# Split and later W1 expert load on the sync queue, and an earlier slot on the vector engine for the low part of the transposed second-layernorm activations

A Trainium2 kernel in raw Bass, reviewed for correctness before it was run.

## The reference

~~~python
import numpy as np
import jax
import jax.numpy as jnp
def _softmax(x, axis=-1):
    return jax.nn.softmax(x, axis=axis)
def _gelu(x):
    return jax.nn.gelu(x, approximate=True)
def _silu(x):
    return jax.nn.silu(x)
def _sigmoid(x):
    return jax.nn.sigmoid(x)
def _layernorm(x, axis=-1, eps=1e-05):
    m = jnp.mean(x, axis=axis, keepdims=True)
    v = jnp.var(x, axis=axis, keepdims=True)
    return (x - m) / jnp.sqrt(v + eps)
def _scatter_add(tgt, idx, src, axis=0):
    return tgt.at[idx].add(src)
def _segment_sum(src, seg, n):
    return jax.ops.segment_sum(src, seg, n)
kernel_name = 'mk_xattn_ffn_d1_seqx_r8_addac0'
def setup_inputs(seed: int=0):
    np.random.seed(seed)
    _w = jnp.asarray
    def _rec_inputs():
        import jax
        import jax.numpy as jnp
        _rk = jax.random.key(seed)
        x = -0.0002928 + 1 * jax.random.normal(jax.random.fold_in(_rk, 1), (16, 256, 128), jnp.float32)
        _lenS = 256 - jax.random.randint(jax.random.fold_in(_rk, 7), (16,), 0, max(1, 256 // 4) + 1, jnp.int32)
        _lenS2 = 64 - jax.random.randint(jax.random.fold_in(_rk, 8), (16,), 0, max(1, 64 // 4) + 1, jnp.int32)
        _ctx_1024P = jax.random.normal(jax.random.fold_in(_rk, 11), (16, 16, 128), jnp.float32)
        _ctx_1024c = jax.random.dirichlet(jax.random.fold_in(_rk, 511), 0.3 * jnp.ones((16,), jnp.float32), (16, 64))
        _ctx_1024t = jnp.einsum('bsk,bkd->bsd', _ctx_1024c, _ctx_1024P)
        _ctx_1024t = _ctx_1024t * jax.lax.rsqrt(jnp.mean(jnp.square(_ctx_1024t)) + 1e-12) * 0.953939
        ctx_1024 = -1.39393e-06 + 0.999914 * (_ctx_1024t + 0.3 * jax.random.normal(jax.random.fold_in(_rk, 611), (16, 64, 128), jnp.float32))
        return (x, ctx_1024)
    x, ctx_1024 = _rec_inputs()
    def _L0_xattn_setup():
        import jax, jax.numpy as jnp
        import numpy as np
        EMBED_DIM = 128
        NUM_HEADS = 16
        HEAD_DIM = EMBED_DIM // NUM_HEADS
        B, NQ, K = (2, 256, 256)
        key = jax.random.key(seed)
        ks = jax.random.split(key, 11)
        s = 1.0 / np.sqrt(EMBED_DIM)
        return {'Q_input': jax.random.normal(ks[0], (B, NQ, EMBED_DIM), jnp.float32), 'K_input': jax.random.normal(ks[1], (B, K, EMBED_DIM), jnp.float32), 'V_input': jax.random.normal(ks[2], (B, K, EMBED_DIM), jnp.float32), 'Wq': jax.random.normal(ks[3], (EMBED_DIM, EMBED_DIM), jnp.float32) * s, 'bq': jnp.zeros((EMBED_DIM,), jnp.float32), 'Wk': jax.random.normal(ks[4], (EMBED_DIM, EMBED_DIM), jnp.float32) * s, 'bk': jnp.zeros((EMBED_DIM,), jnp.float32), 'Wv': jax.random.normal(ks[5], (EMBED_DIM, EMBED_DIM), jnp.float32) * s, 'bv': jnp.zeros((EMBED_DIM,), jnp.float32), 'Wo': jax.random.normal(ks[6], (EMBED_DIM, EMBED_DIM), jnp.float32) * s, 'bo': jnp.zeros((EMBED_DIM,), jnp.float32)}
    _L0_xattn_all = _L0_xattn_setup()
    _L0_xattn_in = {k: v for k, v in _L0_xattn_all.items() if k in ('Wq', 'bq', 'Wk', 'bk', 'Wv', 'bv', 'Wo', 'bo')}
    del _L0_xattn_all
    def _L0_ffn_setup():
        import jax, jax.numpy as jnp
        import numpy as np
        D_MODEL = 128
        D_FF = 512
        NUM_EXPERTS = 8
        B, N = (16, 128)
        key = jax.random.key(seed)
        ks = jax.random.split(key, 7)
        s_in = 1.0 / np.sqrt(D_MODEL)
        s_ff = 1.0 / np.sqrt(D_FF)
        return {'x': jax.random.normal(ks[0], (B, N, D_MODEL), dtype=jnp.float32), 'Wr': jax.random.uniform(ks[1], (D_MODEL, NUM_EXPERTS), jnp.float32, -s_in, s_in), 'br': jax.random.uniform(ks[2], (NUM_EXPERTS,), jnp.float32, -s_in, s_in), 'W1': jax.random.uniform(ks[3], (NUM_EXPERTS, D_MODEL, D_FF), jnp.float32, -s_in, s_in), 'b1': jax.random.uniform(ks[4], (NUM_EXPERTS, D_FF), jnp.float32, -s_in, s_in), 'W2': jax.random.uniform(ks[5], (NUM_EXPERTS, D_FF, D_MODEL), jnp.float32, -s_ff, s_ff), 'b2': jax.random.uniform(ks[6], (NUM_EXPERTS, D_MODEL), jnp.float32, -s_ff, s_ff)}
    _L0_ffn_all = _L0_ffn_setup()
    _L0_ffn_in = {k: v for k, v in _L0_ffn_all.items() if k in ('Wr', 'br', 'W1', 'b1', 'W2', 'b2')}
    del _L0_ffn_all
    return {'x': x, 'ctx_1024': ctx_1024, 'L0_xattn_Wq': _L0_xattn_in['Wq'], 'L0_xattn_bq': _L0_xattn_in['bq'], 'L0_xattn_Wk': _L0_xattn_in['Wk'], 'L0_xattn_bk': _L0_xattn_in['bk'], 'L0_xattn_Wv': _L0_xattn_in['Wv'], 'L0_xattn_bv': _L0_xattn_in['bv'], 'L0_xattn_Wo': _L0_xattn_in['Wo'], 'L0_xattn_bo': _L0_xattn_in['bo'], 'L0_ffn_Wr': _L0_ffn_in['Wr'], 'L0_ffn_br': _L0_ffn_in['br'], 'L0_ffn_W1': _L0_ffn_in['W1'], 'L0_ffn_b1': _L0_ffn_in['b1'], 'L0_ffn_W2': _L0_ffn_in['W2'], 'L0_ffn_b2': _L0_ffn_in['b2']}
def reference(x, ctx_1024, L0_xattn_Wq, L0_xattn_bq, L0_xattn_Wk, L0_xattn_bk, L0_xattn_Wv, L0_xattn_bv, L0_xattn_Wo, L0_xattn_bo, L0_ffn_Wr, L0_ffn_br, L0_ffn_W1, L0_ffn_b1, L0_ffn_W2, L0_ffn_b2):
    import jax
    import jax.numpy as jnp
    def _L0_xattn_ref(Q_input, K_input, V_input, Wq, bq, Wk, bk, Wv, bv, Wo, bo):
        import jax, jax.numpy as jnp
        import numpy as np
        EMBED_DIM = 128
        NUM_HEADS = 16
        HEAD_DIM = EMBED_DIM // NUM_HEADS
        B, NQ, K = (2, 256, 256)
        b, n_q, _ = Q_input.shape
        k = K_input.shape[1]
        Q = Q_input @ Wq.T + bq
        Kp = K_input @ Wk.T + bk
        V = V_input @ Wv.T + bv
        Q = Q.reshape(b, n_q, NUM_HEADS, HEAD_DIM).transpose(0, 2, 1, 3)
        Kp = Kp.reshape(b, k, NUM_HEADS, HEAD_DIM).transpose(0, 2, 1, 3)
        V = V.reshape(b, k, NUM_HEADS, HEAD_DIM).transpose(0, 2, 1, 3)
        scores = jnp.einsum('bhqd,bhkd->bhqk', Q, Kp) / jnp.sqrt(jnp.float32(HEAD_DIM))
        weights = jax.nn.softmax(scores, axis=-1)
        attn = jnp.einsum('bhqk,bhkd->bhqd', weights, V)
        attn = attn.transpose(0, 2, 1, 3).reshape(b, n_q, EMBED_DIM)
        return attn @ Wo.T + bo
    def _L0_ffn_ref(x, Wr, br, W1, b1, W2, b2):
        import jax, jax.numpy as jnp
        import numpy as np
        D_MODEL = 128
        D_FF = 512
        NUM_EXPERTS = 8
        B, N = (16, 128)
        scores = jnp.einsum('bh,he->be', x.mean(axis=1), Wr) + br
        top1 = jnp.argmax(scores, axis=-1)
        w1 = W1[top1]
        c1 = b1[top1]
        w2 = W2[top1]
        c2 = b2[top1]
        h = jax.nn.relu(jnp.einsum('bnh,bhf->bnf', x, w1) + c1[:, None, :])
        out = jnp.einsum('bnf,bfh->bnh', h, w2) + c2[:, None, :]
        return out
    x = x + _L0_xattn_ref(_layernorm(x, axis=-1), ctx_1024, ctx_1024, L0_xattn_Wq, L0_xattn_bq, L0_xattn_Wk, L0_xattn_bk, L0_xattn_Wv, L0_xattn_bv, L0_xattn_Wo, L0_xattn_bo)
    x = x + _L0_ffn_ref(_layernorm(x, axis=-1), L0_ffn_Wr, L0_ffn_br, L0_ffn_W1, L0_ffn_b1, L0_ffn_W2, L0_ffn_b2)
    return x
_drawn_inputs = setup_inputs
def setup_inputs(seed=0):
    import zlib
    import numpy as np
    out = dict(_drawn_inputs(seed))
    spreads = {'L0_xattn_bq': (0.0, 0.1),
     'L0_xattn_bk': (0.0, 0.8),
     'L0_xattn_bv': (0.0, 0.1),
     'L0_xattn_bo': (0.0, 0.1)}
    factors = {'L0_ffn_b1': 3.152}
    for name, (base, spread) in spreads.items():
        noise = np.random.default_rng([zlib.crc32(name.encode()), seed]).standard_normal(out[name].shape)
        drawn = base * np.exp(spread * noise) if base else spread * noise
        out[name] = jnp.asarray(drawn.astype(out[name].dtype))
    for name, factor in factors.items():
        out[name] = (out[name] * factor).astype(out[name].dtype)
    return out
~~~

## The kernel before

This version passed the check below.

Parts that the change does not touch are left out, as marked.

~~~python
import numpy as np
import concourse.bass as bass
from concourse import mybir
from contextlib import ExitStack
F32 = mybir.dt.float32
F32R = mybir.dt.float32r
U32 = mybir.dt.uint32
ALU = mybir.AluOpType
ACT = mybir.ActivationFunctionType
AX_X = mybir.AxisListType.X
P = 128
HEADS = 16
HG = 4
GROUPS = HEADS // HG
PARTS = 3
EPS = 1e-5
_WIDTHS = [("ident", P), ("wq_t", P), ("wk_t", P), ("wr", 8), ("bq_col", 1), ("bk_col", 1), ("k_mask", HG),
           ("v_mask", 64), ("head_sel", HEADS), ("wv_t", P), ("wo_t", P), ("bv_row", P), ("bo_row", P), ("br_row", 8)]
COL = {}
_at = 0
for _name, _w in _WIDTHS:
    COL[_name] = (_at, _at + _w)
    _at += _w
CONST_W = _at
FIRST_W = COL["wv_t"][0]
def xattn_moe_kernel(nc, x, ctx_t, consts, experts, out):
    B, TOK, D = x.shape
    KEYS = ctx_t.shape[2] // 2
    QT = TOK // P
    HD = D // HEADS
    FC = 4
    F = FC * P
    NE = experts.shape[0]
    GR = HG * HD
    SR = PARTS * GR
    MR = SR + HEADS
    GK = HG * KEYS
    PAIRS = HEADS // 2
    SCALE = 1.0 / float(np.sqrt(np.float32(HD)))
    assert D == P and QT == 2 and 2 * KEYS == P and SR == 96
    with ExitStack() as ctx:
        def sb(name, shape, dt=F32):
            return ctx.enter_context(nc.sbuf_tensor(name, shape, dt))
        def psum(name, shape):
            return ctx.enter_context(nc.psum_tensor(name, shape, F32))
        def sem(name):
            return ctx.enter_context(nc.semaphore(name))
# ... lines 48 to 81 left out
        xn2 = sb("xn2", [P, 2, QT, D])
        xn2_t = sb("xn2_t", [P, 2, 2, TOK], F32R)
        w1_all = sb("w1_all", [P, NE, 2, F], F32R)
        w1_parts = sb("w1_parts", [P, 2, 2, F], F32R)
        tok_sum = sb("tok_sum", [P, 2])
        route = sb("route", [1, NE])
        route_top = sb("route_top", [1, 8])
        expert_id = sb("expert_id", [1, 2, 8], U32)
        EW = FC + F + D
        ew = sb("ew", [P, 2, EW])
        hid_t = sb("hid_t", [P, FC, TOK])
        y_sb = sb("y_sb", [P, 2, QT, D])
        ps_max = [psum(f"ps_max{k}", [P, 512]) for k in range(2)]
        ps_pv = psum("ps_pv", [P, 2, TOK])
        ps_q = psum("ps_q", [P, 2, TOK])
        ps_o = psum("ps_o", [P, 2, TOK])
        ps_ring = [psum(f"ps_ring{k}", [P, 2, TOK]) for k in range(3)]
        def const(name):
            a, b = COL[name]
            return cst[:, a:b]
        def b1_of(par, c):
            return ew[:, par, c:c + 1]
        def w2_of(par, c):
            return ew[:, par, FC + c * D:FC + (c + 1) * D]
        def b2_of(par):
            return ew[:, par, FC + F:EW]
        XLOADS = [0, 1, 4, 10, B]
        FIRST_B = B // 4
        POOL_EXPERTS = NE - 3
        KPIECES = [(0, FIRST_B, ps_max[0]), (FIRST_B, 3 * FIRST_B, ps_max[1]), (3 * FIRST_B, B,
                                                              ps_ring[0].rearrange("p a t -> p (a t)"))]
        V_BANKS = [ps_o, ps_pv, ps_ring[1], ps_ring[2]]
        x_in = [sem(f"x_in{k}") for k in range(len(XLOADS) - 1)]
        cst_in = [sem(f"cst_in{k}") for k in range(2)]
        ctx_in = [sem(f"ctx_in{k}") for k in range(2)]
        w1_in = sem("w1_in")
        kstack_in = [sem(f"kstack_in{k}") for k in range(2)]
        qstack_in = [sem(f"qstack_in{k}") for k in range(2)]
        max_in = [sem(f"max_in{k}") for k in range(2)]
        up_in = [sem(f"up_in{k}") for k in range(2)]
        down_in = [sem(f"down_in{k}") for k in range(2)]
        y_out = [sem(f"y_out{k}") for k in range(2)]
        passed = [sem("sp_passed"), sem("dve_passed")]
        sel_done = sem("sel_done")
        khi_copied = sem("khi_copied")
        v_ready = sem("v_ready")
        st1_raw = sem("st1_raw")
        st1_done = sem("st1_done")
        max_done = sem("max_done")
        q_done = sem("q_done")
        inv_done = sem("inv_done")
        attn_done = sem("attn_done")
        x1_done = sem("x1_done")
        st2_raw = sem("st2_raw")
        st2_done = sem("st2_done")
        xn2_done = sem("xn2_done")
        xn2t_low = sem("xn2t_low")
        route_done = sem("route_done")
        top_done = sem("top_done")
        id_done = sem("id_done")
        y_done = sem("y_done")
        w1_low_too = sem("w1_low_too")
        khi_done = sem("khi_done")
        xn1_done = sem("xn1_done")
        xn1t_done = sem("xn1t_done")
        qhi_done = sem("qhi_done")
        qhi_copied = sem("qhi_copied")
        maxt_done = sem("maxt_done")
        hid_done = sem("hid_done")
        exp_done = sem("exp_done")
        xn2t_done = sem("xn2t_done")
        w1_high = sem("w1_high")
        k_proj = sem("k_proj")
# ... lines 155 to 164 left out
        logit_done = sem("logit_done")
        up_done = sem("up_done")
        down_done = sem("down_done")
        half_set = sem("half_set")
# ... lines 169 to 172 left out
        vdiag_done = sem("vdiag_done")
        xbo_done = sem("xbo_done")
        kdiag_done = sem("kdiag_done")
        x1b2_done = sem("x1b2_done")
        ve2_done = sem("ve2_done")
        rstd2_done = sem("rstd2_done")
        w1_low = sem("w1_low")
        LAST = B + 4
        def hold(engine, i):
            if not isinstance(i, int):
                engine.sem_inc(passed[engine is nc.vector], 1)
        def pipeline(engine, step, after_step=None):
            def peeled(t):
                step(0, t, lambda k: 0 <= t + k < B, lambda k: t + k)
                if after_step and t in after_step:
                    after_step[t]()
            for t in range(-3, 5):
                peeled(t)
            with engine.Fori(2, B // 2 - 2) as i:
                for j in (1, 2):
                    step(i, j, lambda k: True, lambda k: 4)
            for t in range(B - 3, LAST):
                peeled(t)
        block = ctx.enter_context(nc.Block())
        @block.sync
        def _(sp):
            def load_x(k):
                a, b = XLOADS[k], XLOADS[k + 1]
                sp.dma_start(x_sb[:, a:b], x[a:b].rearrange("b (p q) d -> p b q d", q=QT)).then_inc(x_in[k], 16)
            load_x(0)
            sp.dma_start(ctx_sb[:, 0:FIRST_B], ctx_t[0:FIRST_B].rearrange("b p k -> p b k")).then_inc(ctx_in[0], 16)
            load_x(1)
            load_x(2)
            load_x(3)
            sp.dma_start(w1_all[:, :, 1, :].bitcast(F32), experts[:, :, 0:F].rearrange("e p c -> p e c")).then_inc(w1_in, 16)
            def stack_k(b0, b1, pieces, landed):
                cols = slice(b0 * KEYS, b1 * KEYS)
                sp.wait_ge(khi_done, pieces)
                sp.wait_ge(khi_copied, 2 * pieces)
                for g in range(GROUPS):
                    sp.dma_start(k_stack[:, g, cols], k_parts[GR * g:GR * (g + 1), :, cols].bitcast(F32)
                                 ).then_inc(landed, 16)
            def step(i, j, has, age):
                if has(1):
                    n, u, par = 2 * i + j + 1, i + (j + 1) // 2, (j + 1) % 2
                    sp.wait_ge(q_done, n + 1)
                    sp.wait_ge(qhi_copied, n + 1)
                    hold(sp, i)
                    if age(1) >= 2:
                        sp.wait_ge(s_done, GROUPS * (n - 1))
                    for g in range(GROUPS):
                        sp.dma_start(q_stack[0:SR, par, g, :].bitcast(F32),
                                     q_parts[GR * g:GR * (g + 1), par].bitcast(F32)).then_inc(qstack_in[par], 16)
                if has(-4):
                    n, par = 2 * i + j - 4, (j - 4) % 2
                    sp.wait_ge(y_done, n + 1)
                    sp.dma_start(out[bass.ds(n, 1)].rearrange("b (p q) d -> p (b q d)", q=QT),
                                 y_sb[:, par].rearrange("p q d -> p (q d)")).then_inc(y_out[par], 16)
                if has(0):
                    n, par = 2 * i + j, j % 2
                    sp.wait_ge(maxt_done, n + 1)
                    sp.dma_start(q_stack[SR:MR, par].bitcast(F32),
                                 negmax_t[:, par, :].bitcast(F32).unsqueeze(1).to_broadcast([HEADS, GROUPS, TOK])
                                 ).then_inc(max_in[par], 16)
                if has(-2):
                    n, par = 2 * i + j - 2, (j - 2) % 2
                    if age(-2) == 0:
                        sp.wait_ge(w1_low, POOL_EXPERTS)
                        sp.wait_ge(w1_low_too, NE - POOL_EXPERTS)
                    sp.wait_ge(id_done, n + 1)
                    hold(sp, i)
                    if age(-2) >= 2:
                        sp.wait_ge(down_done, n - 1)
                        sp.wait_ge(x1b2_done, n - 1)
                        hold(sp, i)
                    e = sp.value_load(expert_id[0:1, par, 0:1], min_val=0, max_val=NE - 1)
                    sp.dma_start(w1_parts[:, par].rearrange("p a c -> p (a c)").bitcast(F32),
                                 w1_all[:, bass.ds(e, 1)].rearrange("p o a c -> p (o a c)").bitcast(F32)
                                 ).then_inc(up_in[par], 16)
                    sp.dma_start(ew[:, par], experts[bass.ds(e, 1), :, F:].rearrange("o p c -> p (o c)")
                                 ).then_inc(down_in[par], 16)
            pipeline(sp, step, {-2: lambda: stack_k(0, FIRST_B, 1, kstack_in[0]),
                                0: lambda: stack_k(FIRST_B, B, len(KPIECES), kstack_in[1])})
            for par in range(2):
                sp.wait_ge(y_out[par], 16 * (B // 2))
        @block.gpsimd
        def _(pool):
            nc.gpsimd.memset(minus_half[:], -0.5).then_inc(half_set, 1)
            nc.gpsimd.memset(eps_sb[:], EPS).then_inc(half_set, 1)
            nc.gpsimd.memset(minus_one[:], -1.0).then_inc(half_set, 1)
            def rsqrt(n, par, mv, ve, rstd, st_done, ve_done, rstd_done):
                pool.wait_ge(st_done, n + 1)
                nc.gpsimd.tensor_tensor(ve[:, par], mv[:, par, :, 1:2], eps_sb[:].unsqueeze(2), ALU.add
                                        ).then_inc(ve_done, 1)
                pool.wait_ge(ve_done, n + 1)
                nc.gpsimd.tensor_tensor(rstd[:, par], ve[:, par], minus_half[:].unsqueeze(2), ALU.pow
                                        ).then_inc(rstd_done, 1)
            def diag_k(i, j, age):
                n, par = 2 * i + j, j % 2
                if age == 0:
                    pool.wait_ge(kstack_in[0], 16 * GROUPS)
                if age >= 2:
                    pool.wait_ge(s_done, GROUPS * (n - 1))
                for g in range(GROUPS):
                    nc.gpsimd.tensor_tensor(
                        k_diag[0:SR, par, g * GK:(g + 1) * GK].rearrange("r (h k) -> r h k", h=HG),
                        k_stack[:, g, bass.ds(n * KEYS, KEYS)].unsqueeze(1).to_broadcast([SR, HG, KEYS]),
                        const("k_mask")[0:SR].unsqueeze(2).to_broadcast([SR, HG, KEYS]), ALU.mult
                    ).then_inc(kdiag_done, 1)
            def step(i, j, has, age):
                if has(-1):
                    n, par = 2 * i + j - 1, (j - 1) % 2
                    if age(-1) >= 2:
                        pool.wait_ge(x1_done, n - 1)
                    nc.gpsimd.tensor_tensor(x_bo[:, par], x_sb[:, bass.ds(n, 1)].rearrange("p o q d -> p (o q) d"),
                                            const("bo_row").unsqueeze(1).to_broadcast([P, QT, D]), ALU.add
                                            ).then_inc(xbo_done, 1)
# ... lines 290 to 319 left out
                    nc.gpsimd.tensor_tensor(x1_b2[:], x1[:, par],
                                            b2_of(par).unsqueeze(1).to_broadcast([P, QT, D]), ALU.add
                                            ).then_inc(x1b2_done, 1)
                if has(1) and age(1) != 1:
                    diag_k(i, j + 1, age(1))
            def constants_loaded():
                pool.wait_ge(cst_in[0], 16)
                pool.wait_ge(cst_in[1], 16)
            def low_w1(first, last):
                for e in range(first, last):
                    pool.wait_ge(w1_high, e + 1)
                    nc.gpsimd.tensor_tensor(w1_all[:, e, 1, :], w1_all[:, e, 1, :].bitcast(F32),
                                            w1_all[:, e, 0, :].bitcast(F32), ALU.subtract).then_inc(w1_low, 1)
            def after_two():
                low_w1(4, POOL_EXPERTS)
                pool.wait_ge(kstack_in[1], 16 * GROUPS)
            pool.wait_ge(half_set, 3)
            pipeline(pool, step, {-2: constants_loaded,
                                  0: lambda: low_w1(0, 2), 1: lambda: low_w1(2, 4), 2: after_two})
        @block.scalar
        def _(act):
            act.dma_start(cst[:, 0:FIRST_W], consts[:, 0:FIRST_W]).then_inc(cst_in[0], 16)
            act.dma_start(cst[:, FIRST_W:], consts[:, FIRST_W:]).then_inc(cst_in[1], 16)
            act.dma_start(ctx_sb[:, FIRST_B:], ctx_t[FIRST_B:].rearrange("b p k -> p b k")).then_inc(ctx_in[1], 16)
            act.wait_ge(half_set, 1)
            nc.scalar.activation(table_in[:], minus_half[:], ACT.Exp)
            def high_k(pieces):
                for c in pieces:
                    a, b, bank = KPIECES[c]
                    act.wait_ge(k_proj, c + 1)
                    nc.scalar.activation(k_parts[:, 0, a * KEYS:b * KEYS],
                                         bank[:, 0:(b - a) * KEYS], ACT.Identity,
                                         bias=const("bk_col")).then_inc(khi_done, 1)
            def high_w1(first, last):
                act.wait_ge(w1_in, 16)
                for e in range(first, last):
                    nc.scalar.copy(w1_all[:, e, 0, :], w1_all[:, e, 1, :].bitcast(F32)).then_inc(w1_high, 1)
            def exp_group(i, j, g):
                n = 2 * i + j
                act.wait_ge(s_done, GROUPS * n + g + 1)
                nc.scalar.activation(probs_t[:, 2 * g:2 * g + 2, :], ps_ring[(2 + g) % 3][:], ACT.Exp,
                                     scale=SCALE).then_inc(exp_done, 1)
            def relu(i, j, half):
                n, par = 2 * i + j, j % 2
                for c in (2 * half, 2 * half + 1):
                    act.wait_ge(up_done, 2 * n + half + 1)
                    nc.scalar.activation(hid_t[:, c, :], ps_ring[half][:, c % 2, :], ACT.Relu,
                                         bias=b1_of(par, c)).then_inc(hid_done, 1)
            def step(i, j, has, age):
                if has(-1):
                    if age(-1) >= 1:
                        act.wait_ge(pv_done, 2 * i + j - 1)
                    exp_group(i, j - 1, 0)
                if has(1):
                    n, u, par = 2 * i + j + 1, i + (j + 1) // 2, (j + 1) % 2
                    act.wait_ge(q_proj, n + 1)
                    if age(1) >= 2:
                        act.wait_ge(qstack_in[par], 16 * GROUPS * u)
                    nc.scalar.activation(q_parts[:, par, 0, :], ps_q[:, 1, :], ACT.Identity,
                                         bias=const("bq_col")).then_inc(qhi_done, 1)
                    act.wait_ge(qhi_done, n + 1)
                    nc.scalar.copy(q_parts[:, par, 2, :], q_parts[:, par, 0, :].bitcast(F32)).then_inc(qhi_copied, 1)
                if has(-1):
                    for g in range(1, GROUPS):
                        exp_group(i, j - 1, g)
                if has(-2):
                    n, par = 2 * i + j - 2, (j - 2) % 2
                    act.wait_ge(tr2_done, n + 1)
                    if age(-2) >= 2:
                        act.wait_ge(up_done, 2 * (n - 1))
                        act.wait_ge(logit_done, n - 1)
                    nc.scalar.activation(xn2_t[:, par, 0, :], ps_o[:, 1, :], ACT.Identity,
                                         accum_out=tok_sum[:, par:par + 1]).then_inc(xn2t_done, 1)
                if has(2):
                    n, par = 2 * i + j + 2, j % 2
                    act.wait_ge(shift1_done, n + 1)
                    if age(2) >= 2:
                        act.wait_ge(tr1_done, n - 1)
                    for q in range(QT):
                        nc.scalar.activation(xn1[:, par, q, :],
# ... lines 400 to 402 left out
                if has(0):
                    n, u, par = 2 * i + j, i + j // 2, j % 2
                    act.wait_ge(tmax_done, n + 1)
                    if age(0) >= 2:
                        act.wait_ge(max_in[par], 16 * u)
                    nc.scalar.copy(negmax_t[:, par, :], ps_max[1][0:HEADS, 0:TOK]).then_inc(maxt_done, 1)
                if has(1) and age(1) == 0:
                    high_k([1, 2])
                if has(2):
                    n = 2 * i + j + 2
                    act.wait_ge(tr1_done, n + 1)
                    if age(2) >= 1:
                        act.wait_ge(q_proj, n)
                    nc.scalar.copy(xn1_t[:], ps_q[:, 0, :]).then_inc(xn1t_done, 1)
                if has(-3):
                    act.wait_ge(down_in[(j - 3) % 2], 16 * (i + (j - 3) // 2 + 1))
                    if age(-3) >= 1:
                        act.wait_ge(down_done, 2 * i + j - 3)
                    relu(i, j - 3, 0)
                    relu(i, j - 3, 1)
            pipeline(act, step, {-2: lambda: high_k([0]), 0: lambda: high_w1(0, NE // 2),
                                 1: lambda: high_w1(NE // 2, NE)})
        @block.tensor
        def _(pe):
            ident = const("ident")
            pe.wait_ge(cst_in[0], 16)
            def project_k(pieces):
                for c in pieces:
                    a, b, bank = KPIECES[c]
                    pe.wait_ge(ctx_in[min(c, 1)], 16)
                    nc.tensor.matmul(bank[:, 0:(b - a) * KEYS], const("wk_t"), ctx_sb[:, a:b, 0:KEYS],
# ... lines 434 to 479 left out
            def up(i, j, half, exp_before):
# ... lines 481 to 483 left out
                for c in (2 * half, 2 * half + 1):
                    for w_part, x_part in ((0, 0), (0, 1), (1, 0)):
                        mm = nc.tensor.matmul(ps_ring[half][:, c % 2, :], w1_parts[:, par, w_part, c * P:(c + 1) * P],
                                              xn2_t[:, par, x_part, :], start=(w_part + x_part == 0),
                                              stop=(w_part == 1))
                mm.then_inc(up_done, 1)
            def down(i, j, half):
                n, par = 2 * i + j, j % 2
# ... lines 492 to 499 left out
            def heads_product(i, j, bank, part, weights, done):
# ... lines 501 to 508 left out
                mm.then_inc(done, 1)
            def step(i, j, has, age):
                if has(0):
                    n, u, par = 2 * i + j, i + j // 2, j % 2
                    pe.wait_ge(qstack_in[par], 16 * GROUPS * (u + 1))
                    pe.wait_ge(kdiag_done, GROUPS * (n + 1))
                    if age(0) == 0:
                        pe.wait_ge(khi_copied, 2 * len(KPIECES))
                    scores_for_max(i, j, 0, age(0))
                if has(-1):
# ... lines 519 to 545 left out
                if has(-2):
                    n, par = 2 * i + j - 2, (j - 2) % 2
                    pe.wait_ge(xn2_done, QT * (n + 1))
                    if age(-2) >= 1:
                        pe.wait_ge(xn2t_low, n)
                    for q in range(QT):
                        mm = nc.tensor.transpose(ps_o[:, 1, q * P:(q + 1) * P], xn2[:, par, q, :], ident)
                    mm.then_inc(tr2_done, 1)
                if has(-1):
# ... lines 555 to 559 left out
                    heads_product(i, j - 1, ps_q, 0,
                                  lambda a, c: cst[:, COL["v_mask"][0] + 32 * a:COL["v_mask"][0] + 32 * (a + 1)],
                                  sum_done)
                if has(-2):
                    n, par = 2 * i + j - 2, (j - 2) % 2
                    pe.wait_ge(xn2t_done, n + 1)
                    nc.tensor.matmul(ps_o[0:1, 0, 0:NE], tok_sum[:, par:par + 1], const("wr"),
                                     start=True, stop=True).then_inc(logit_done, 1)
                if has(0):
# ... lines 569 to 575 left out
                if has(-1):
# ... lines 577 to 581 left out
                    pe.wait_ge(vdiag_done, n + 1)
                    heads_product(i, j - 1, ps_pv, 1, lambda a, c: v_diag[:, par, c, :], pv_done)
                if has(-3):
                    n, u, par = 2 * i + j - 3, i + (j - 3) // 2, (j - 3) % 2
                    pe.wait_ge(up_in[par], 16 * (u + 1))
                    pe.wait_ge(xn2t_low, n + 1)
                    up(i, j - 3, 0, has(-1))
                if has(2):
# ... lines 590 to 600 left out
                if has(-1):
# ... lines 602 to 605 left out
                    for q in range(QT):
                        mm = nc.tensor.matmul(ps_o[:, 0, q * P:(q + 1) * P], attn_t[:, q * P:(q + 1) * P],
                                              const("wo_t"), start=True, stop=True)
                    mm.then_inc(o_proj, 1)
            pipeline(pe, step, {-2: lambda: project_k([0]), 0: banks_emptied})
        @block.vector
        def _(dve):
            dve.wait_ge(x_in[0], 16)
            def low_k(pieces):
                for c in pieces:
                    b0, b1, bank = KPIECES[c]
                    cols = slice(b0 * KEYS, b1 * KEYS)
                    dve.wait_ge(khi_done, c + 1)
                    nc.vector.scalar_tensor_tensor(
                        out=k_parts[:, 2, cols], in0=bank[:, 0:(b1 - b0) * KEYS], scalar=const("bk_col"),
                        in1=k_parts[:, 0, cols].bitcast(F32), op0=ALU.add, op1=ALU.subtract).then_inc(khi_copied, 1)
                    nc.vector.tensor_copy(k_parts[:, 1, cols], k_parts[:, 0, cols].bitcast(F32)
                                          ).then_inc(khi_copied, 1)
            def first_k():
# ... lines 625 to 627 left out
            def rest():
                a, b = COL["head_sel"]
                for par in range(2):
                    nc.vector.tensor_copy(
                        k_diag[SR:MR, par, :].rearrange("r (h k) -> r h k", h=HEADS),
                        cst[SR:MR, a:b].unsqueeze(2).to_broadcast([HEADS, HEADS, KEYS])).then_inc(sel_done, 1)
                low_k([1, 2])
                v_of([0])
            def v_of(quarters):
                for c in quarters:
                    dve.wait_ge(v_proj, c + 1)
                    nc.vector.tensor_tensor(v_sb[:, 4 * c:4 * (c + 1), :],
                                            V_BANKS[c].rearrange("p a (b d) -> p (a b) d", d=D),
                                            const("bv_row").unsqueeze(1).to_broadcast([P, 4, D]), ALU.add
                                            ).then_inc(v_ready, 1)
            def low_w1():
                dve.wait_ge(w1_high, NE)
                for e in range(POOL_EXPERTS, NE):
                    nc.vector.tensor_tensor(w1_all[:, e, 1, :], w1_all[:, e, 1, :].bitcast(F32),
                                            w1_all[:, e, 0, :].bitcast(F32), ALU.subtract).then_inc(w1_low_too, 1)
            def later():
                v_of([1, 2, 3])
                dve.wait_ge(x_in[2], 16)
            def reduce_max(i, j, q, half):
                n, par = 2 * i + j, j % 2
                dve.wait_ge(smax_done, 4 * n + 2 * q + half + 1)
                nc.vector.tensor_reduce(negmax[:, par, q, half * 8:(half + 1) * 8],
                                        ps_max[half][:].rearrange("p (h k) -> p h k", k=KEYS),
                                        AX_X, ALU.max, negate=True).then_inc(max_done, 1)
            def step(i, j, has, age):
                if has(0):
                    if age(0) >= 2:
                        dve.wait_ge(tmax_done, 2 * i + j - 1)
                    if has(-2):
                        dve.wait_ge(st2_raw, 2 * i + j - 1)
                    reduce_max(i, j, 0, 0)
                elif has(-2):
                    dve.wait_ge(st2_raw, 2 * i + j - 1)
                if has(-2):
                    par = (j - 2) % 2
                    for q in range(QT):
                        st = nc.vector.bn_aggr(mv2[:, par, q, :], stats2[:, par, q, :])
                    st.then_inc(st2_done, 1)
                if has(0):
                    reduce_max(i, j, 0, 1)
                if has(1):
                    n, u, par = 2 * i + j + 1, i + (j + 1) // 2, (j + 1) % 2
                    dve.wait_ge(qhi_done, n + 1)
                    if age(1) >= 2:
                        dve.wait_ge(qstack_in[par], 16 * GROUPS * u)
                    nc.vector.scalar_tensor_tensor(
                        out=q_parts[:, par, 1, :], in0=ps_q[:, 1, :], scalar=const("bq_col"),
                        in1=q_parts[:, par, 0, :].bitcast(F32), op0=ALU.add, op1=ALU.subtract
                    ).then_inc(q_done, 1)
                if has(-3):
                    n, par = 2 * i + j - 3, (j - 3) % 2
                    dve.wait_ge(xn2t_done, n + 1)
                    if age(-3) >= 2:
                        dve.wait_ge(up_done, 2 * (n - 1))
                    nc.vector.tensor_tensor(xn2_t[:, par, 1, :], ps_o[:, 1, :], xn2_t[:, par, 0, :].bitcast(F32),
                                            ALU.subtract).then_inc(xn2t_low, 1)
                if has(-2):
                    n, par = 2 * i + j - 2, (j - 2) % 2
                    dve.wait_ge(rstd2_done, n + 1)
                    if age(-2) >= 2:
                        dve.wait_ge(tr2_done, n - 1)
                    for q in range(QT):
                        nc.vector.tensor_scalar(xn2[:, par, q, :], x1[:, par, q, :], mv2[:, par, q, 0:1],
                                                rstd2[:, par, q, :], ALU.subtract, ALU.mult).then_inc(xn2_done, 1)
                if has(0):
                    reduce_max(i, j, 1, 0)
                    reduce_max(i, j, 1, 1)
                if has(-4):
                    n, par = 2 * i + j - 4, (j - 4) % 2
                    dve.wait_ge(down_done, n + 1)
                    dve.wait_ge(x1b2_done, n + 1)
                    if age(-4) >= 1:
                        dve.wait_ge(y_out[1 - par], 16 * (i + (j - 5) // 2 + 1))
                    nc.vector.tensor_tensor(y_sb[:, par], ps_pv[:, 0, :].rearrange("p (q d) -> p q d", q=QT),
                                            x1_b2[:], ALU.add).then_inc(y_done, 1)
                if has(-1):
                    n = 2 * i + j - 1
                    dve.wait_ge(sum_done, n + 1)
                    if age(-1) >= 1:
                        dve.wait_ge(attn_done, n)
                    nc.vector.reciprocal(inv_sum[:], ps_q[:, 0, :]).then_inc(inv_done, 1)
                if has(-2):
                    n, u, par = 2 * i + j - 2, i + (j - 2) // 2, (j - 2) % 2
                    dve.wait_ge(logit_done, n + 1)
                    if age(-2) >= 1:
                        dve.wait_ge(id_done, n)
                    if age(-2) >= 2:
                        dve.wait_ge(up_in[par], 16 * u)
                    nc.vector.scalar_tensor_tensor(out=route[:], in0=ps_o[0:1, 0, 0:NE], scalar=1.0 / TOK,
                                                   in1=const("br_row")[0:1], op0=ALU.mult, op1=ALU.add
                                                   ).then_inc(route_done, 1)
                if has(-1):
                    n = 2 * i + j - 1
                    dve.wait_ge(inv_done, n + 1)
                    dve.wait_ge(pv_done, n + 1)
                    if age(-1) >= 1:
                        dve.wait_ge(o_proj, n)
                    nc.vector.tensor_tensor(attn_t[:], ps_pv[:, 1, :], inv_sum[:], ALU.mult).then_inc(attn_done, 1)
                if has(3):
                    n, par = 2 * i + j + 3, (j + 3) % 2
                    if has(-2):
                        dve.wait_ge(route_done, n - 4)
                    for q in range(QT):
                        st = nc.vector.bn_stats(stats1[:, par, q, :],
                                                x_sb[:, bass.ds(n, 1), q, :].rearrange("p o d -> p (o d)"))
                    st.then_inc(st1_raw, 1)
                elif has(-2):
                    dve.wait_ge(route_done, 2 * i + j - 1)
                if has(-2):
                    nc.vector.max(route_top[:], route[:]).then_inc(top_done, 1)
                if has(-2):
                    dve.wait_ge(top_done, 2 * i + j - 1)
                if has(3):
                    dve.wait_ge(st1_raw, 2 * i + j + 4)
                    if age(3) >= 2:
                        dve.wait_ge(shift1_done, 2 * i + j + 2)
                if has(-1):
                    n, par = 2 * i + j - 1, (j - 1) % 2
                    dve.wait_ge(o_proj, n + 1)
                    dve.wait_ge(xbo_done, n + 1)
                    if age(-1) >= 2:
                        dve.wait_ge(x1b2_done, n - 1)
                    nc.vector.tensor_tensor(x1[:, par], ps_o[:, 0, :].rearrange("p (q d) -> p q d", q=QT),
                                            x_bo[:, par], ALU.add).then_inc(x1_done, 1)
                if has(-2):
                    nc.vector.max_index(expert_id[:, (j - 2) % 2, :], route_top[:], route[:]).then_inc(id_done, 1)
                if has(3):
                    par = (j + 3) % 2
                    for q in range(QT):
                        st = nc.vector.bn_aggr(mv1[:, par, q, :], stats1[:, par, q, :])
                    st.then_inc(st1_done, 1)
                if has(-1):
                    n, par = 2 * i + j - 1, (j - 1) % 2
                    dve.wait_ge(x1_done, n + 1)
                    for q in range(QT):
                        st = nc.vector.bn_stats(stats2[:, par, q, :], x1[:, par, q, :])
                    st.then_inc(st2_raw, 1)
            pipeline(dve, step, {-3: lambda: dve.wait_ge(x_in[1], 16), -2: first_k, -1: rest, 0: later, 2: low_w1,
                                 4: lambda: dve.wait_ge(x_in[3], 16)})
_ARGS = ["x", "ctx_t", "consts", "experts"]
def kernel(**inputs):
# ... lines 774 to 777 left out
    B, TOK, D = x.shape
    KEYS = ctx.shape[1]
    W1, W2 = a["L0_ffn_W1"], a["L0_ffn_W2"]
    NE, _, F = W1.shape
    HD = D // HEADS
# ... lines 783 to 801 left out
    consts = np.concatenate([parts[name] for name in COL], axis=1)
    experts = np.concatenate([
        W1,
        a["L0_ffn_b1"].reshape(NE, F // P, P).transpose(0, 2, 1),
        W2.reshape(NE, F // P, P, D).transpose(0, 2, 1, 3).reshape(NE, P, F // P * D),
        np.broadcast_to(a["L0_ffn_b2"][:, None, :], (NE, P, D)),
    ], axis=2)
    arrays = {"x": x, "ctx_t": np.concatenate([ctx, ctx], axis=1).transpose(0, 2, 1), "consts": consts, "experts": experts}
    nc = _bacc.Bacc("TRN2", target_bir_lowering=False, num_devices=1)
    in_map, args = {}, []
    for name in _ARGS:
        v = np.ascontiguousarray(arrays[name])
        in_map[f"in_{name}"] = v
        args.append(nc.dram_tensor(f"in_{name}", v.shape, mybir.dt.from_np(v.dtype), kind="ExternalInput").ap())
    args.append(nc.dram_tensor("out_y", x.shape, F32, kind="ExternalOutput").ap())
# ... lines 817 to 820 left out
~~~

## The change

The single large DMA that fetched all eight experts' W1 becomes eight per-expert DMAs in two halves, each half with its own semaphore. They are issued from the sync queue after the prologue's urgent transfers, so the early q and k stacking does not queue behind 2 MiB of weights. On the vector engine, the subtraction that forms the low part of `xn2_t` moves from the next pipeline step into the step that transposes the activations, right after the routing logits are read. The low part is then ready well before the expert's up projection needs it.

~~~diff
--- before.py
+++ after.py
@@ -113,9 +113,9 @@
         V_BANKS = [ps_o, ps_pv, ps_ring[1], ps_ring[2]]
         x_in = [sem(f"x_in{k}") for k in range(len(XLOADS) - 1)]
         cst_in = [sem(f"cst_in{k}") for k in range(2)]
         ctx_in = [sem(f"ctx_in{k}") for k in range(2)]
-        w1_in = sem("w1_in")
+        w1_in = [sem(f"w1_in{k}") for k in range(2)]
         kstack_in = [sem(f"kstack_in{k}") for k in range(2)]
         qstack_in = [sem(f"qstack_in{k}") for k in range(2)]
         max_in = [sem(f"max_in{k}") for k in range(2)]
         up_in = [sem(f"up_in{k}") for k in range(2)]
@@ -203,9 +203,11 @@
             sp.dma_start(ctx_sb[:, 0:FIRST_B], ctx_t[0:FIRST_B].rearrange("b p k -> p b k")).then_inc(ctx_in[0], 16)
             load_x(1)
             load_x(2)
             load_x(3)
-            sp.dma_start(w1_all[:, :, 1, :].bitcast(F32), experts[:, :, 0:F].rearrange("e p c -> p e c")).then_inc(w1_in, 16)
+            def load_w1(first, last):
+                for e in range(first, last):
+                    sp.dma_start(w1_all[:, e, 1, :].bitcast(F32), experts[e, :, 0:F]).then_inc(w1_in[2 * e // NE], 16)
             def stack_k(b0, b1, pieces, landed):
                 cols = slice(b0 * KEYS, b1 * KEYS)
                 sp.wait_ge(khi_done, pieces)
                 sp.wait_ge(khi_copied, 2 * pieces)
@@ -250,10 +252,13 @@
                                  w1_all[:, bass.ds(e, 1)].rearrange("p o a c -> p (o a c)").bitcast(F32)
                                  ).then_inc(up_in[par], 16)
                     sp.dma_start(ew[:, par], experts[bass.ds(e, 1), :, F:].rearrange("o p c -> p (o c)")
                                  ).then_inc(down_in[par], 16)
-            pipeline(sp, step, {-2: lambda: stack_k(0, FIRST_B, 1, kstack_in[0]),
-                                0: lambda: stack_k(FIRST_B, B, len(KPIECES), kstack_in[1])})
+            def after_zero():
+                stack_k(FIRST_B, B, len(KPIECES), kstack_in[1])
+                load_w1(NE // 2, NE)
+            pipeline(sp, step, {-2: lambda: stack_k(0, FIRST_B, 1, kstack_in[0]), -1: lambda: load_w1(0, NE // 2),
+                                0: after_zero})
             for par in range(2):
                 sp.wait_ge(y_out[par], 16 * (B // 2))
         @block.gpsimd
         def _(pool):
@@ -350,9 +355,9 @@
                     nc.scalar.activation(k_parts[:, 0, a * KEYS:b * KEYS],
                                          bank[:, 0:(b - a) * KEYS], ACT.Identity,
                                          bias=const("bk_col")).then_inc(khi_done, 1)
             def high_w1(first, last):
-                act.wait_ge(w1_in, 16)
+                act.wait_ge(w1_in[2 * first // NE], 16 * (last - first))
                 for e in range(first, last):
                     nc.scalar.copy(w1_all[:, e, 0, :], w1_all[:, e, 1, :].bitcast(F32)).then_inc(w1_high, 1)
             def exp_group(i, j, g):
                 n = 2 * i + j
@@ -678,15 +683,8 @@
                     nc.vector.scalar_tensor_tensor(
                         out=q_parts[:, par, 1, :], in0=ps_q[:, 1, :], scalar=const("bq_col"),
                         in1=q_parts[:, par, 0, :].bitcast(F32), op0=ALU.add, op1=ALU.subtract
                     ).then_inc(q_done, 1)
-                if has(-3):
-                    n, par = 2 * i + j - 3, (j - 3) % 2
-                    dve.wait_ge(xn2t_done, n + 1)
-                    if age(-3) >= 2:
-                        dve.wait_ge(up_done, 2 * (n - 1))
-                    nc.vector.tensor_tensor(xn2_t[:, par, 1, :], ps_o[:, 1, :], xn2_t[:, par, 0, :].bitcast(F32),
-                                            ALU.subtract).then_inc(xn2t_low, 1)
                 if has(-2):
                     n, par = 2 * i + j - 2, (j - 2) % 2
                     dve.wait_ge(rstd2_done, n + 1)
                     if age(-2) >= 2:
@@ -720,8 +718,15 @@
                         dve.wait_ge(up_in[par], 16 * u)
                     nc.vector.scalar_tensor_tensor(out=route[:], in0=ps_o[0:1, 0, 0:NE], scalar=1.0 / TOK,
                                                    in1=const("br_row")[0:1], op0=ALU.mult, op1=ALU.add
                                                    ).then_inc(route_done, 1)
+                if has(-2):
+                    n, par = 2 * i + j - 2, (j - 2) % 2
+                    dve.wait_ge(xn2t_done, n + 1)
+                    if age(-2) >= 2:
+                        dve.wait_ge(up_done, 2 * (n - 1))
+                    nc.vector.tensor_tensor(xn2_t[:, par, 1, :], ps_o[:, 1, :], xn2_t[:, par, 0, :].bitcast(F32),
+                                            ALU.subtract).then_inc(xn2t_low, 1)
                 if has(-1):
                     n = 2 * i + j - 1
                     dve.wait_ge(inv_done, n + 1)
                     dve.wait_ge(pv_done, n + 1)
~~~

## The check

The check is the build for the chip, then a run in the instruction-level simulator with its race detector on. The run must end, and the outputs must be finite and agree with the reference within bounds. The ways it can end:

A. it passes
B. a data race: two accesses to the same memory (SBUF, PSUM or DRAM) that nothing orders, a PSUM bank conflict among them
C. a semaphore race: a wait that different increments can meet, or an increment or clear that is not ordered with a wait and can change what the wait sees
D. deadlock or hang: instructions wait on each other for ever, whether the build finds the cycle, the simulator stops, or the run times out
E. NaN or inf turns up in an output or on the way
F. wrong values: finite, but they differ from the reference by more than the check allows
G. a read of memory that was never written or still holds another tile's data, or an access out of bounds
H. the build refuses the kernel: no space, an operand or instruction that the hardware rules do not allow, or a check of the builder such as low-precision accumulation
I. the chip stops the program with an error

## The review, before the run

**W1 semaphore counts.** `w1_in[2 * e // NE]` with NE = 8 sends experts 0..3 to semaphore 0 and 4..7 to semaphore 1, so each totals 4 × 16 = 64. `high_w1(0, 4)` waits on index 0 for 64, and `high_w1(4, 8)` waits on index 1 for 64. Several DMAs in flight share one semaphore. The Trainium skill's DMA page warns that a partial count does not say which transfer landed, but both waits ask for the full total. `kstack_in` already works this way.

**W1 data.** The destination `w1_all[:, e, 1, :]` and the source `experts[e, :, 0:F]` are both [128, 512] fp32. ACT copies slot 1 to slot 0 after its wait. Pool waits `w1_high, e + 1` and DVE waits `w1_high, NE` before rewriting slot 1, so both are ordered behind the DMA through ACT. SP gathers from `w1_all` only after `w1_low` reaches 5 and `w1_low_too` reaches 3.

**Deadlock from the later issue.**
- The first half is issued after SP step -1. That step needs `q_done` 1 and `qhi_copied` 1, made in DVE and ACT step -1. ACT waits for this half only after its step 0.
- The second half is issued after SP step 0. It needs `q_done` 2, `qhi_copied` 2, `maxt_done` 1, `khi_done` 3 and `khi_copied` 6.
- Those come from ACT steps -1 and 0, DVE step 0 and `rest`. ACT waits for this half only after step 1.
- The q-stack DMA that PE step 0 needs precedes the first load in SP order. Pool's `low_w1` calls and DVE's `low_w1` after step 2 stay where they were. No cycle appears.

**New waits on DVE.** In step t the subtraction is for n = t-2. DVE has just waited `logit_done, n + 1`, and PE issues that matmul only after `xn2t_done, n + 1`. ACT waited `up_done, 2 * (n - 1)` under the same age condition before producing it. Both moved waits are therefore already met and cannot block.

**`xn2_t` reuse.** The overwritten low slot was read by up(n-2), which the retained `up_done` wait covers. The up projection for n still waits `xn2t_low, n + 1`. ACT overwrites the high slot for n+2 only after `tr2_done`, and PE reaches that transpose only after `xn2t_low` covers n+1.

**Bank of `ps_o`.** This place deserves the least trust, because the Trainium skill's PSUM page treats any two engines in one bank and quadrant as a collision, even at disjoint columns.
- Before the read: transposes(n) and ACT's read are covered by `xn2t_done`, the logit write by `logit_done`, and o_proj(n) by the `o_proj` wait in the previous DVE step.
- After the read: o_proj(n+1) at the end of PE step t consumes `attn_t`. Its wait lines are not shown, but the consumed data demands `attn_done`. DVE makes that after the subtraction. The code already lets a later DVE increment cover earlier instructions, as with `st.then_inc` on only the last q.
- transposes(n+1) wait `xn2t_low` ≥ n+1.
- Logits use `ps_o[0:1, 0, 0:NE]`. Their `start=True` clears accumulate bits, not the data in `ps_o[:, 1]`.

**Ordering lost by the move.** The old `xn2t_low` in step t also followed DVE's `ps_q` read for `q_done`, which could have protected the sum product in `ps_q[:, 0]`. PE still waits `xn2_done, QT * (n + 1)` just before. That DVE instruction also follows the `q_done` read in the same step, so the protection remains. At t = 1 neither wait existed before, so the passing version did not rely on them there.

**Edges.** At t = 2, n = 0 and both age waits are skipped. At t = 17, n = 15 is formed without an attention product beside it, and PE step 18 waits for 16. In the loop, `par = (j - 2) % 2` matches n's parity. There are sixteen increments in all, as before.

**Numerics.** The operands and values are the same; only the time differs.

A 88%, B 5%, C 1%, D 3%, E 0.5%, F 1%, G 0.5%, H 1%, I 0%
Forecast: A

## The result

The version passed the check.

## An earlier try

An earlier version of this change failed with a semaphore race:

~~~text
SemaphoreRace: SP (I-87) increments semaphore 108:w1_in from 64 to 80 and is not ordered after Activation (I-904)'s wait for it >= 64, which can be met by SP (I-69) (incremented it to 16), SP (I-70) (incremented it to 32), SP (I-71) (incremented it to 48), SP (I-72) (incremented it to 64) and also by SP (I-70) (incremented it to 32), SP (I-71) (incremented it to 48), SP (I-72) (incremented it to 64) and this update: on hardware the wait may pass after either.
~~~

From that version to this one:

~~~diff
--- before.py
+++ after.py
@@ -108,19 +108,19 @@
         XLOADS = [0, 1, 4, 10, B]
         FIRST_B = B // 4
         POOL_EXPERTS = NE - 3
         KPIECES = [(0, FIRST_B, ps_max[0]), (FIRST_B, 3 * FIRST_B, ps_max[1]), (3 * FIRST_B, B,
                                                               ps_ring[0].rearrange("p a t -> p (a t)"))]
         V_BANKS = [ps_o, ps_pv, ps_ring[1], ps_ring[2]]
         x_in = [sem(f"x_in{k}") for k in range(len(XLOADS) - 1)]
         cst_in = [sem(f"cst_in{k}") for k in range(2)]
         ctx_in = [sem(f"ctx_in{k}") for k in range(2)]
-        w1_in = sem("w1_in")
+        w1_in = [sem(f"w1_in{k}") for k in range(2)]
         kstack_in = [sem(f"kstack_in{k}") for k in range(2)]
         qstack_in = [sem(f"qstack_in{k}") for k in range(2)]
         max_in = [sem(f"max_in{k}") for k in range(2)]
         up_in = [sem(f"up_in{k}") for k in range(2)]
         down_in = [sem(f"down_in{k}") for k in range(2)]
         y_out = [sem(f"y_out{k}") for k in range(2)]
         passed = [sem("sp_passed"), sem("dve_passed")]
         sel_done = sem("sel_done")
         khi_copied = sem("khi_copied")
@@ -200,19 +200,19 @@
                 a, b = XLOADS[k], XLOADS[k + 1]
                 sp.dma_start(x_sb[:, a:b], x[a:b].rearrange("b (p q) d -> p b q d", q=QT)).then_inc(x_in[k], 16)
             load_x(0)
             sp.dma_start(ctx_sb[:, 0:FIRST_B], ctx_t[0:FIRST_B].rearrange("b p k -> p b k")).then_inc(ctx_in[0], 16)
             load_x(1)
             load_x(2)
             load_x(3)
             def load_w1(first, last):
                 for e in range(first, last):
-                    sp.dma_start(w1_all[:, e, 1, :].bitcast(F32), experts[e, :, 0:F]).then_inc(w1_in, 16)
+                    sp.dma_start(w1_all[:, e, 1, :].bitcast(F32), experts[e, :, 0:F]).then_inc(w1_in[2 * e // NE], 16)
             def stack_k(b0, b1, pieces, landed):
                 cols = slice(b0 * KEYS, b1 * KEYS)
                 sp.wait_ge(khi_done, pieces)
                 sp.wait_ge(khi_copied, 2 * pieces)
                 for g in range(GROUPS):
                     sp.dma_start(k_stack[:, g, cols], k_parts[GR * g:GR * (g + 1), :, cols].bitcast(F32)
                                  ).then_inc(landed, 16)
             def step(i, j, has, age):
                 if has(1):
@@ -350,19 +350,19 @@
             nc.scalar.activation(table_in[:], minus_half[:], ACT.Exp)
             def high_k(pieces):
                 for c in pieces:
                     a, b, bank = KPIECES[c]
                     act.wait_ge(k_proj, c + 1)
                     nc.scalar.activation(k_parts[:, 0, a * KEYS:b * KEYS],
                                          bank[:, 0:(b - a) * KEYS], ACT.Identity,
                                          bias=const("bk_col")).then_inc(khi_done, 1)
             def high_w1(first, last):
-                act.wait_ge(w1_in, 16 * last)
+                act.wait_ge(w1_in[2 * first // NE], 16 * (last - first))
                 for e in range(first, last):
                     nc.scalar.copy(w1_all[:, e, 0, :], w1_all[:, e, 1, :].bitcast(F32)).then_inc(w1_high, 1)
             def exp_group(i, j, g):
                 n = 2 * i + j
                 act.wait_ge(s_done, GROUPS * n + g + 1)
                 nc.scalar.activation(probs_t[:, 2 * g:2 * g + 2, :], ps_ring[(2 + g) % 3][:], ACT.Exp,
                                      scale=SCALE).then_inc(exp_done, 1)
             def relu(i, j, half):
                 n, par = 2 * i + j, j % 2
~~~

## Which parts matter

Each of these was run through the same check:

- the change without its part at lines 682 to 688 (from `if has(-3):`) of the kernel before: failed with a data race ("RaceCondition: Single-core race (core 0) / READ(xn2_t) without proper synchronization with prior op WRITE(xn2_t) which is DVE instruction #397, but this READ is only synchronized with DVE instructions through #396. / Prior Instruction I-3087 : DVE TensorTensor wait:S[up_done]>=28 out=[dt.float32r@xn2_t_set+768:[[1024, 128], [1, 256]]] in=[dt.float32@ps_o_set+256:[[512, 128], [1, 256]], dt.float32@xn2_t_set+512:[[1024, 128], [1, 256]]] op=AluOpType.subtract  update:S[xn2t_low]++1")
- the change without its part at lines 724 to 724 (from `if has(-1):`) of the kernel before: deadlocked ("DeadlockException: Deadlock detected! / simulate(): machine quiescent with 13 timeline(s) still parked — deadlock: /   core 0 I-143: parked on SemWait { wait: SyncWait { sync_type: semaphore, id: 148, ant_name: Some("maxt_done"), wait_mode: sem_ge_imm, wait_value: Some(4), wait_reg: None }, receive_overhead_ns: 0 }")

## Why

**The W1 semaphores.** The earlier try decides this place. It had one `w1_in`, and ACT waited for `16 * last`, which is 64 for the first half. SP issues the second half after its step 0, and nothing orders those DMAs after ACT's wait.

The tool names four updates to 64 and a fifth from 64 to 80. Three of the first four plus the fifth also make 64. The wait could then pass with one of experts 0..3 not landed, and ACT would copy that slot too soon.

In the passing version `w1_in[2 * e // NE]` sends experts 0..3 to index 0 and 4..7 to index 1. `act.wait_ge(w1_in[2 * first // NE], 16 * (last - first))` asks for 64 at each index, and 64 is all that index ever gets. No other subset reaches it. Keeping `16 * last` on the second semaphore would ask for 128 of 64 and hang (not run).

**The issue point on SP.** The second half is issued after SP step 0, and ACT waits for it after its own step 1. Placed after SP step 2, it would follow SP's wait for `maxt_done` 3. ACT produces that in step 2, behind its W1 wait, so the two would block each other (not run).

**One increment of `xn2t_low` per n.** Two runs decide this.

With the old block kept as well, the race report shows a write waiting for `up_done` 28. Since `2 * (n - 1)` is 28, n is 15. The offset 768 is parity 1, low part, which agrees. With both blocks, step t ends at 2(t-2)+1 increments, so step 17 ends at 31.

PE's up for n = 15 in step 18 asks for 16, which is met long before the old block's write in step 18. In steps up to 17, `pe.wait_ge(xn2_done, QT * (n + 1))` still orders PE after the old block, because DVE makes `xn2_done` later in the same step. In step 18 `has(-2)` is false and that cover is gone. The read is not named in the report; in the printed code only `up` reads the low part.

With the new block left out, nothing increments `xn2t_low`.
- PE in step 3 has n = 1 and age 1, so `pe.wait_ge(xn2t_low, n)` never passes. It stands before the transposes that make `tr2_done` 2.
- ACT in step 3 waits for `tr2_done` 2, and its copy that makes `maxt_done` 4 stands after that wait.
- SP in step 3 waits for `maxt_done` 4, the one wait the tool prints.

So SP waits for ACT, ACT for PE, and PE for a block that is not there.

**The bank of `ps_o`.** In step t DVE reads `ps_o[:, 1, :]` for n = t-2. Before it, `dve.wait_ge(logit_done, n + 1)` puts the transposes and the logit write behind. The output projection in PE step t-1 is behind DVE's `o_proj` wait in step t-1.

After it, the transposes of step t+1 wait for `xn2t_low` t-1, which this subtraction makes. The output projection of step t uses `attn_t`, which DVE writes after the subtraction. Moving the block to a place between that `attn_t` write and DVE's next `o_proj` wait could let the projection overlap the read (not run).

**The reuse of `xn2_t`.** `dve.wait_ge(up_done, 2 * (n - 1))` covers up(n-2), the last reader of the slot.

**Not settled.** PE's own wait for `attn_done` is not in the printed lines, so only the pass vouches for it. No run tried the W1 move and the subtraction move separately, and no timing is shown, so any gain in speed is open.

## On a chip

The simulator's pass leaves open how the eight W1 loads overlap in time on a chip and whether the schedule gains anything; nothing shown measures either. The Trainium skill's PSUM page says that two engines in one bank and quadrant at once raise an error, mostly with wrong data, so on a chip the `ps_o` orderings rest on the waits in the code and on DVE's program order, which the race detector accepted.

## The review in hindsight

The review was right. Two steps decided it.

On the loads it counted per index, "each totals 4 × 16 = 64", and noted that "both waits ask for the full total". The earlier try failed for lack of exactly this property.

On the vector engine it showed that "Both moved waits are therefore already met and cannot block". It then followed `ps_o` through the transposes, the logits and the output projection on both sides of the read. It also asked what the old position of `xn2t_low` had ordered, and found `xn2_done` still covering `ps_q`.

It marked the `attn_done` wait as not shown and inferred it from the data, which is as far as the printed lines allow. Its closing count, "sixteen increments in all, as before", is the property that both runs with a part left out break. There is no real flaw in it.

## What to carry to other kernels

When one load is split into several that are issued at different times, compare each wait with every increment its semaphore can receive by then: a wait for part of the total can be met by the wrong subset. Give each batch its own semaphore and wait for its full count. When a producer moves to another pipeline step, check that it still increments as often per item as the waits on it count, and follow the last trips separately, where a neighbouring wait that covered a gap may no longer be issued.
